# A change to a kernel

A Trainium2 kernel in raw Bass. Each change is traced through the code before it is run; then its result is given, and at the end why.

## The inputs

From the reference program:

~~~python
kernel_name = 'mk_conv_preact_d1_conv_nchw2048_r2_a66e94'
_drawn_inputs = setup_inputs
def setup_inputs(seed: int=0):
    np.random.seed(seed)
    _w = jnp.asarray
    def _rec_inputs():
        import jax
        import jax.numpy as jnp
        _gk = jax.random.key(seed)
        x = -9.26e-05 + 0.9999 * jax.random.normal(jax.random.fold_in(_gk, 1), (4, 1024, 48, 48), jnp.float32)
        return x
    x = _rec_inputs()
    def _L0_conv_setup():
        import jax, jax.numpy as jnp
        import numpy as np
        N, C, H, WD = (4, 1024, 48, 48)
        KH = 9
        key = jax.random.key(seed)
        k1, k2, k3 = jax.random.split(key, 3)
        fea = jax.random.normal(k1, (N, C, H, WD), dtype=jnp.float32)
        W = jax.random.normal(k2, (C, C, KH, 1), dtype=jnp.float32) * 0.01
        b = jax.random.normal(k3, (C,), dtype=jnp.float32) * 0.01
        return {'fea': fea, 'W': W, 'b': b}
    _L0_conv_all = _L0_conv_setup()
    _L0_conv_in = {k: v for k, v in _L0_conv_all.items() if k in ('W', 'b')}
    del _L0_conv_all
    return {'x': x, 'L0_conv_W': _L0_conv_in['W'], 'L0_conv_b': _L0_conv_in['b']}
def setup_inputs(seed=0):
    import zlib
    import numpy as np
    out = dict(_drawn_inputs(seed))
    spreads = {}
    factors = {'L0_conv_b': 8.0}
    for name, (base, spread) in spreads.items():
        noise = np.random.default_rng([zlib.crc32(name.encode()), seed]).standard_normal(out[name].shape)
        drawn = base * np.exp(spread * noise) if base else spread * noise
        out[name] = jnp.asarray(drawn.astype(out[name].dtype))
    for name, factor in factors.items():
        out[name] = (out[name] * factor).astype(out[name].dtype)
    return out
~~~

## The kernel

This version passes the check below. Lines that stand in the diff are not repeated here, as marked.

~~~python
from contextlib import ExitStack
import numpy as np
import concourse.bass as bass
from concourse import mybir
from concourse.alu_op_type import AluOpType as ALU
F32 = mybir.dt.float32
# ... lines 7 to 32 stand in the diff
        def sem(name):
# ... lines 34 to 45 stand in the diff
        delta = sb("delta", [P, K * NI])
        spread = sb("spread", [P, K * NI])
        gn_mean = sb("gn_mean", [P, K * NI])
        gn_var = sb("gn_var", [P, K * NI])
        gn_root = sb("gn_root", [P, K * NI])
        gn_std = sb("gn_std", [P, K * NI])
# ... lines 52 to 71 stand in the diff
        stats_done = sem("stats_done")
        const_ready = sem("const_ready")
        bn_step = sem("bn_step")
        moments_ready = sem("moments_ready")
        mean_summed = sem("mean_summed")
        spread_ready = sem("spread_ready")
# ... lines 78 to 95 stand in the diff
        def _(sp):
# ... lines 97 to 223 stand in the diff
            dve.wait_ge(bn_step, 1)
            for q in range(0, P, GN_GROUP):
                dve.memset(group_avg[q:q + GN_GROUP, q:q + GN_GROUP], 1.0 / GN_GROUP)
# ... lines 227 to 234 stand in the diff
                    channel_stats((d_ring, x_ring)[g % 2], g, range(c * TC, (c + 1) * TC)).then_inc(stats_done, 1)
# ... lines 236 to 243 stand in the diff
                if k >= 1:
                    channel_moments(k - 1)
# ... lines 246 to 261 stand in the diff
            dve.scalar_tensor_tensor(out=delta[:, :], in0=spread[:, :], scalar=-0.5, in1=gn_var[:, :],
                                     op0=ALU.mult, op1=ALU.mult).then_inc(bn_step, 1)
# ... lines 264 to 390 stand in the diff
    ins = [nc.dram_tensor(name, a.shape, F32, kind="ExternalInput").ap() for name, a in arrays.items()]
    down_rows = nc.dram_tensor("down_rows", x_rows.shape, F32, kind="Internal").ap()
# ... lines 393 to 396 stand in the diff
~~~

## The check

Each version is built for the chip and then run in the instruction-level simulator with its race detector on. The run must end, and the outputs must be finite and agree with the reference within bounds. A version can fail by a data race, a semaphore race, a deadlock, NaN or inf, wrong values, a read of memory that it has not written, or a refusal by the build. The simulator fills memory that was never written with NaN and refuses most reads of bytes that still belong to an earlier tile. The race detector takes semaphore waits and drains, with what follows from them, as order. Queue order serves between TensorE's matmuls and transposes, except in the row-tile case below; on another engine it does not order a compute instruction's write after an earlier compute instruction's read, whatever the distance. It also counts as data races, when nothing orders them, two engines on one PSUM bank and 32-partition quadrant, reads included; two matmuls from different row tiles of one tiling mode into one bank and quadrant; and two Pool instructions in which different Q7 cores both read or both write the same 16 partitions, the cores being counted from each operand's start partition. A wait on an engine's compute instruction covers its earlier compute instructions. Most reads of SBUF or PSUM bytes last written under another tensor's name are refused, padding included.

## Change 1, to the kernel above

~~~diff
--- before.py
+++ after.py
@@ -7,26 +7,51 @@
 F32R = mybir.dt.float32r
 ACT = mybir.ActivationFunctionType
 P = 128
-SLOTS = 8
+K = 8
+KB = 4
+C = 1024
+H = 48
+NI = 4
+WIDTH = 48
+COLS = NI * WIDTH
+CHUNKS = 3
+W16 = WIDTH // CHUNKS
+Q = 64
+HALF = 512
+B32 = 32
+QUADS = 4
 GN_GROUP = 32
 GN_EPS = 1e-5
+BN_DIM = 6
+RING = 8
+GROUPS = H // RING
+LAST = GROUPS - 1
 STAT_CHUNKS = 4
-DVE_LO = 3
-WAVE = 5
-BN_DIM = 6
+TC = K // STAT_CHUNKS
+ROWS = H - 1
+STEPS = CHUNKS * ROWS * 2
+DOWN = CHUNKS * ROWS
+JOBS = STEPS + 1
+XN_SLOTS = 4
+ACT_QUADS = 2
+BANKS = 8
+W_TILES = 16
+W_POOL = 13
+XN_AHEAD = 2
+SLOT_AT = ((0, 0), (0, 1), (P, 1), (P, 0))
+PAIR_AT = ((0, 2), (0, 1), (1, 2), (P, 1))
+def row_of(i):
+    step = i // CHUNKS
+    return step + 1 if step < ROWS else 2 * ROWS - 1 - step
+def blocks_of(j):
+    return ((j + 1) % 2, j % 2)
+def first_done(i):
+    return 2 * i + 1
+def second_done(i):
+    return 2 * i + 2
+def members(j):
+    return [i for i in (j - 1, j) if 0 <= i < STEPS]
 def build(nc, x_rows, w_t, bias, down_rows, out_rows):
-    H, _, row_elems = x_rows.shape
-    K = w_t.shape[0]
-    C = w_t.shape[2]
-    NI = 4
-    COLS = row_elems // K
-    WIDTH = COLS // NI
-    GROUPS = H // SLOTS
-    STEPS = 2 * (H - 1)
-    TC = K // STAT_CHUNKS
-    LAST = GROUPS - 1
-    assert GROUPS % 2 == 0 and K == SLOTS
-    assert H % SLOTS == 0 and STEPS % 2 == 0 and C == K * P and 2 * COLS <= 512
     with ExitStack() as ctx:
         def sb(name, shape, dt=F32):
             return ctx.enter_context(nc.sbuf_tensor(name, shape, dt))
@@ -34,12 +59,12 @@
             return ctx.enter_context(nc.semaphore(name))
         w_hi = sb("w_hi", [P, K, C], F32R)
         w_lo = sb("w_lo", [P, K, C], F32R)
-        carry = sb("carry", [P, 2, K, 2, COLS], F32R)
-        xn = sb("xn", [P, 2, K * COLS])
-        x_ring = sb("x_ring", [P, SLOTS, K * COLS])
-        d_ring = sb("d_ring", [P, SLOTS, K * COLS])
-        work = sb("work", [P, K * COLS])
-        summed = sb("summed", [P, 2, COLS])
+        st_hi = sb("st_hi", [P, K, 2 * P], F32R)
+        st_lo = sb("st_lo", [P, K, 2 * P], F32R)
+        x_ring = sb("x_ring", [P, RING, K * COLS])
+        d_ring = sb("d_ring", [P, RING, K * COLS])
+        xn = sb("xn", [P, XN_SLOTS, K * Q])
+        turn = sb("turn", [P, 3 * HALF])
         bias_sb = sb("bias_sb", [P, K])
         group_avg = sb("group_avg", [P, P])
         moments = sb("moments", [P, K * NI, 2])
@@ -52,20 +77,59 @@
         gn_rstd = sb("gn_rstd", [P, K * NI])
         eps = sb("eps", [P, 1])
         table_probe = sb("table_probe", [P, 1])
-        bank = [ctx.enter_context(nc.psum_tensor(f"bank{m}", [P, 512], F32)) for m in range(K)]
-        bn = work[:, 0:K * NI * GROUPS * BN_DIM].rearrange("p (c s) -> p c s", c=K * NI)
-        act_part = work[:, :].rearrange("p (m c) -> p m c", m=K)
-        def tile(ring, slot, k):
-            return ring[:, slot, k * COLS:(k + 1) * COLS]
-        w_raw = [d_ring[:, k + 1, 0:C] for k in range(K - 1)] + [xn[:, 0, 0:C]]
+        bank = [ctx.enter_context(nc.psum_tensor(f"bank{b}", [P, HALF], F32)) for b in range(BANKS)]
+        blocks = turn[:, 0:ACT_QUADS * P]
+        channels = [turn[:, (1 + t) * HALF:(2 + t) * HALF].rearrange("p (k c) -> p k c", k=KB) for t in range(2)]
+        bn = turn[:, 0:K * NI * GROUPS * BN_DIM].rearrange("p (c s) -> p c s", c=K * NI)
+        raw_area = d_ring[:, 1:RING, :].rearrange("p r e -> p (r e)")
+        w_raw = [raw_area[:, t * HALF:(t + 1) * HALF] for t in range(W_TILES)]
+        def w_place(t):
+            o, n = divmod(t, K)
+            return o, KB * blocks_of(o)[n // KB] + n % KB
+        def w_order(o, k):
+            b = blocks_of(o).index(k // KB)
+            return K * o + KB * b + k % KB
+        def w_cols(w, o, k):
+            return w[:, k, o * HALF:(o + 1) * HALF]
+        def stat_cols(ring, i):
+            return ring[:, :, i * WIDTH:(i + 1) * WIDTH]
+        def x_chunk(h, c, k0=0, k1=K):
+            row = x_ring[:, h % RING, :].rearrange("p (k n w) -> p k n w", k=K, n=NI)
+            return row[:, k0:k1, :, c * W16:(c + 1) * W16]
+        def d_chunk(h, c, k0=0, k1=K):
+            row = d_ring[:, h % RING, :].rearrange("p (k c e) -> p k c e", k=K, c=CHUNKS)
+            return row[:, k0:k1, c, :]
+        def xn_chunk(i, k0=0, k1=K):
+            return xn[:, i % XN_SLOTS, :].rearrange("p (k e) -> p k e", k=K)[:, k0:k1, :]
         def by_image(ap):
-            return ap.rearrange("p (n w) -> p n w", w=WIDTH)
-        def spread_over_width(table, k):
-            return table[:, k * NI:(k + 1) * NI].unsqueeze(2).broadcast_to([P, NI, WIDTH])
+            return ap.rearrange("p k (n w) -> p k n w", n=NI)
+        def table(t, k0=0, k1=K):
+            v = t[:, :].rearrange("p (k n) -> p k n", k=K)[:, k0:k1, :]
+            return v.unsqueeze(3).broadcast_to([P, k1 - k0, NI, W16])
+        def slot(st, i, k0, k1):
+            base, parity = SLOT_AT[i % 4]
+            return st[:, k0:k1, base:base + P].rearrange("p k (c s) -> p k c s", s=2)[:, :, :, parity]
+        def stationary(st, j, k):
+            if len(members(j)) == 1:
+                return slot(st, members(j)[0], k, k + 1).rearrange("p k c -> p (k c)")
+            base, step = PAIR_AT[j % 4]
+            return st[:, k, base:base + P] if step == 1 else st[:, k, base:base + 2 * P - base:2]
+        def source(t, q, u):
+            return t[q * B32:(q + 1) * B32, u * P:(u + 1) * P].rearrange("p (k a) -> p k a", k=KB)
+        def target(j, q, u):
+            return channels[j % 2][u * B32:(u + 1) * B32, :, q * B32:(q + 1) * B32]
+        def used(j):
+            return Q * len(members(j))
+        def product_of(j, i):
+            if j % 2 == 0:
+                half = 1 if SLOT_AT[i % 4][0] and len(members(j)) == 2 else 0
+                return channels[j % 2][:, :, half * Q:(half + 1) * Q]
+            parity = SLOT_AT[i % 4][1]
+            return channels[j % 2].rearrange("p k (c s) -> p k c s", s=2)[:, :, :, parity]
         stat_loaded = [[sem(f"stat_loaded{a}_{c}") for c in range(STAT_CHUNKS)] for a in range(2)]
         last_loaded = [sem(f"last_loaded{k}") for k in range(K)]
         bias_loaded = sem("bias_loaded")
-        w_loaded = [sem(f"w_loaded{k}") for k in range(K)]
+        w_loaded = [sem(f"w_loaded{t}") for t in range(W_TILES)]
         w_hi_ready = sem("w_hi_ready")
         w_lo_ready = sem("w_lo_ready")
         w_lo_rest_ready = sem("w_lo_rest_ready")
@@ -78,18 +142,24 @@
         var_summed = sem("var_summed")
         std_ready = sem("std_ready")
         gn_ready = sem("gn_ready")
-        x_loaded = [sem(f"x_loaded{j}") for j in range(SLOTS)]
-        d_loaded = [sem(f"d_loaded{j}") for j in range(SLOTS)]
-        d_stored = [sem(f"d_stored{j}") for j in range(SLOTS)]
-        out_stored = [sem(f"out_stored{j}") for j in range(SLOTS)]
+        first_centred = sem("first_centred")
+        first_row = sem("first_row")
+        first_hi = sem("first_hi")
+        first_lo = sem("first_lo")
+        x_loaded = [sem(f"x_loaded{j}") for j in range(RING)]
+        d_loaded = [sem(f"d_loaded{j}") for j in range(RING)]
+        d_stored = [sem(f"d_stored{j}") for j in range(RING)]
+        out_stored = [sem(f"out_stored{j}") for j in range(RING)]
         centred = sem("centred")
         xn_ready = sem("xn_ready")
-        psum_ready = sem("psum_ready")
-        act_ready = sem("act_ready")
-        sum_ready = sem("sum_ready")
-        row_ready = sem("row_ready")
+        acc_ready = sem("acc_ready")
+        blocks_ready = sem("blocks_ready")
+        blocks_moved = sem("blocks_moved")
+        direct_done = sem("direct_done")
+        rectified = sem("rectified")
+        y_ready = sem("y_ready")
         hi_ready = sem("hi_ready")
-        carry_ready = sem("carry_ready")
+        lo_ready = sem("lo_ready")
         out_ready = sem("out_ready")
         block = ctx.enter_context(nc.Block())
         @block.sync
@@ -97,127 +167,139 @@
             for g in range(LAST):
                 area = g % 2
                 ring = (d_ring, x_ring)[area]
-                h0 = H - SLOTS * (g + 1)
+                h0 = H - RING * (g + 1)
                 for c in range(STAT_CHUNKS):
                     if g >= 2:
                         sp.wait_ge(stats_done, (g - 2) * STAT_CHUNKS + c + 1)
                     cols = slice(c * TC * COLS, (c + 1) * TC * COLS)
                     sp.dma_start(ring[:, :, cols],
-                                 x_rows[h0:h0 + SLOTS, :, cols].rearrange("h p e -> p h e")
+                                 x_rows[h0:h0 + RING, :, cols].rearrange("h p e -> p h e")
                                  ).then_inc(stat_loaded[area][c], 16)
             for k in range(K):
                 if k % TC == 0:
                     sp.wait_ge(stats_done, (LAST - 2) * STAT_CHUNKS + k // TC + 1)
                 cols = slice(k * COLS, (k + 1) * COLS)
-                sp.dma_start(x_ring[:, :, cols], x_rows[0:SLOTS, :, cols].rearrange("h p e -> p h e")
+                sp.dma_start(x_ring[:, :, cols], x_rows[0:RING, :, cols].rearrange("h p e -> p h e")
                              ).then_inc(last_loaded[k], 16)
             sp.wait_ge(stats_done, LAST * STAT_CHUNKS)
-            for k in range(K):
-                sp.dma_start(w_raw[k], w_t[k]).then_inc(w_loaded[k], 16)
-            def down_row(g, j):
-                h = SLOTS * g + j
-                sp.wait_ge(xn_ready, K * h)
-                sp.dma_start(x_ring[:, j, :], x_rows[bass.ds(h + SLOTS, 1), :, :].rearrange("o p e -> p (o e)")
-                             ).then_inc(x_loaded[j], 16)
-                sp.wait_ge(row_ready, K * h + K)
-                sp.dma_start(down_rows[bass.ds(h, 1), :, :].rearrange("o p e -> p (o e)"), d_ring[:, j, :]
-                             ).then_inc(d_stored[j], 16)
-            sp.wait_ge(row_ready, K)
-            with sp.Fori(0, GROUPS - 1) as g:
-                for j in range(SLOTS):
-                    down_row(g, j)
-            def up_row(back, j, load_x, load_d):
-                done = SLOTS * back + SLOTS - j
-                h = (back * -SLOTS) + (H - SLOTS + j)
-                sp.wait_ge(out_ready, K * done)
-                sp.dma_start(out_rows[bass.ds(h, 1), :, :].rearrange("o p e -> p (o e)"), x_ring[:, j, :]
-                             ).then_inc(out_stored[j], 16)
-                if load_d:
-                    sp.wait_ge(d_stored[j], 16 * (GROUPS - 1))
-                    sp.dma_start(d_ring[:, j, :],
-                                 down_rows[bass.ds(h - SLOTS, 1), :, :].rearrange("o p e -> p (o e)")
-                                 ).then_inc(d_loaded[j], 16)
-                if load_x:
-                    above = (j + 1) % SLOTS
-                    stored = back + 1 if j < SLOTS - 1 else back
-                    sp.wait_ge(out_stored[above], 16 * stored)
-                    sp.dma_start(x_ring[:, above, :],
-                                 x_rows[bass.ds(h + 1 - SLOTS, 1), :, :].rearrange("o p e -> p (o e)")
-                                 ).then_inc(x_loaded[above], 16)
-            for j in reversed(range(SLOTS)):
-                up_row(0, j, j < SLOTS - 1, True)
-            with sp.Fori(1, GROUPS - 1) as back:
-                for j in reversed(range(SLOTS)):
-                    up_row(back, j, True, True)
-            for j in reversed(range(1, SLOTS)):
-                up_row(GROUPS - 1, j, j == SLOTS - 1, False)
-            for k in range(K):
-                sp.wait_ge(out_ready, K * (H - 1) + k + 1)
-                sp.dma_start(out_rows[0, :, k * COLS:(k + 1) * COLS], tile(x_ring, 0, k)).then_inc(out_stored[0], 16)
-            sp.wait_ge(out_stored[0], 16 * (GROUPS - 1 + K))
-            for j in range(1, SLOTS):
-                sp.wait_ge(out_stored[j], 16 * GROUPS)
+            for t in range(W_TILES):
+                o, k = w_place(t)
+                sp.dma_start(w_raw[t], w_t[k, :, o * HALF:(o + 1) * HALF]
+                             ).then_inc(w_loaded[t], 16)
+            sp.wait_ge(first_row, 4)
+            sp.dma_start(down_rows[0, :, :], d_ring[:, 0, :]).then_inc(d_stored[0], 16)
+            sp.dma_start(x_ring[:, 0, :], x_rows[RING, :, :]).then_inc(x_loaded[0], 16)
+            for h in range(1, H - RING):
+                sp.wait_ge(y_ready, second_done(CHUNKS * h - 1))
+                sp.dma_start(down_rows[h, :, :], d_ring[:, h % RING, :]).then_inc(d_stored[h % RING], 16)
+                sp.dma_start(x_ring[:, h % RING, :], x_rows[h + RING, :, :]).then_inc(x_loaded[h % RING], 16)
+            for h in reversed(range(H)):
+                sp.wait_ge(out_ready, CHUNKS * (H - h))
+                sp.dma_start(out_rows[h, :, :], x_ring[:, h % RING, :]).then_inc(out_stored[h % RING], 16)
+                if h >= RING:
+                    sp.wait_ge(d_stored[h % RING], 16 * LAST)
+                    sp.dma_start(d_ring[:, h % RING, :], down_rows[h - RING, :, :]).then_inc(d_loaded[h % RING], 16)
+                above = h + 1
+                if RING <= above < H:
+                    sp.wait_ge(out_stored[above % RING], 16 * ((H - 1 - above) // RING + 1))
+                    sp.dma_start(x_ring[:, above % RING, :], x_rows[above - RING, :, :]
+                                 ).then_inc(x_loaded[above % RING], 16)
+            for r in range(RING):
+                sp.wait_ge(out_stored[r], 16 * GROUPS)
         @block.gpsimd
         def _(pool):
-            for k in range(K - DVE_LO):
-                pool.wait_ge(w_hi_ready, k + 1)
-                pool.tensor_tensor(w_lo[:, k, :], w_raw[k], w_hi[:, k, :].bitcast(F32),
+            for t in range(W_POOL):
+                o, k = w_place(t)
+                pool.wait_ge(w_hi_ready, t + 1)
+                pool.tensor_tensor(w_cols(w_lo, o, k), w_raw[t], w_cols(w_hi, o, k).bitcast(F32),
                                    ALU.subtract).then_inc(w_lo_ready, 1)
             pool.wait_ge(gn_ready, 1)
-            def normalise(g, j, reloaded, reused):
-                h = SLOTS * g + j
-                if reloaded:
-                    pool.wait_ge(x_loaded[j], 16 * g)
-                for k in range(K):
-                    if reused:
-                        pool.wait_ge(row_ready, K * (h - 2) + k + 1)
-                    dst = by_image(tile(xn, j % 2, k))
-                    pool.tensor_tensor(dst, by_image(tile(x_ring, j, k)), spread_over_width(gn_mean, k),
-                                       ALU.subtract).then_inc(centred, 1)
-                    pool.wait_ge(centred, K * (h - 1) + k + 1)
-                    pool.tensor_tensor(dst, dst, spread_over_width(gn_rstd, k), ALU.mult).then_inc(xn_ready, 1)
-            for j in range(1, SLOTS):
-                if j == 2:
-                    pool.wait_ge(w_lo_rest_ready, DVE_LO)
-                normalise(0, j, False, j > 2)
-            with pool.Fori(1, GROUPS) as g:
-                for j in range(SLOTS):
-                    normalise(g, j, True, True)
-            def output(back, j, loaded, made=carry_ready):
-                done = SLOTS * back + SLOTS - j
-                if loaded:
-                    pool.wait_ge(x_loaded[j], 16 * (GROUPS - 1 + back))
-                for k in range(K):
-                    pool.wait_ge(made, K * (H - 2 + done) + k + 1)
-                    pool.tensor_tensor(tile(x_ring, j, k), tile(x_ring, j, k), tile(d_ring, j, k),
-                                       ALU.add).then_inc(out_ready, 1)
-            for j in reversed(range(SLOTS)):
-                output(0, j, False)
-            with pool.Fori(1, GROUPS - 1) as back:
-                for j in reversed(range(SLOTS)):
-                    output(back, j, True)
-            for j in reversed(range(1, SLOTS)):
-                output(GROUPS - 1, j, True)
-            output(GROUPS - 1, 0, True, row_ready)
+            def normalise(i):
+                h, c = row_of(i), i % CHUNKS
+                if h >= RING:
+                    pool.wait_ge(x_loaded[h % RING], 16 * (h // RING))
+                if i >= XN_SLOTS:
+                    pool.wait_ge(y_ready, second_done(i - XN_SLOTS))
+                dst = by_image(xn_chunk(i))
+                pool.tensor_tensor(dst, x_chunk(h, c), table(gn_mean), ALU.subtract).then_inc(centred, 1)
+                pool.wait_ge(centred, i + 1)
+                pool.tensor_tensor(dst, dst, table(gn_rstd), ALU.mult).then_inc(xn_ready, 1)
+            def output(i):
+                h, c = row_of(i), i % CHUNKS
+                if h < H - RING:
+                    pool.wait_ge(x_loaded[h % RING], 16 * (LAST + (H - 1 - h) // RING))
+                if i >= STEPS - CHUNKS:
+                    pool.wait_ge(y_ready, second_done(i))
+                pool.tensor_tensor(x_chunk(h, c), x_chunk(h, c), by_image(d_chunk(h, c)), ALU.add).then_inc(out_ready, 1)
+            def split_lo(j, i):
+                b = j % 2
+                pool.wait_ge(hi_ready, first_done(i) if i == j else second_done(i))
+                pool.tensor_tensor(slot(st_lo, i + CHUNKS, b * KB, (b + 1) * KB),
+                                  d_chunk(row_of(i), i % CHUNKS, b * KB, (b + 1) * KB),
+                                  slot(st_hi, i + CHUNKS, b * KB, (b + 1) * KB).bitcast(F32),
+                                  ALU.subtract).then_inc(lo_ready, 1)
+            for i in range(XN_AHEAD):
+                normalise(i)
+            for j in range(JOBS):
+                for i in members(j):
+                    if i < STEPS - CHUNKS:
+                        split_lo(j, i)
+                if j + XN_AHEAD < DOWN:
+                    normalise(j + XN_AHEAD)
+                if DOWN - CHUNKS <= j - 1:
+                    output(j - 1)
         @block.scalar
         def _(act):
             act.dma_start(bias_sb[:, :], bias).then_inc(bias_loaded, 16)
+            def w_round(t):
+                o, k = w_place(t)
+                act.wait_ge(w_loaded[t], 16)
+                act.activation(w_cols(w_hi, o, k), w_raw[t], ACT.Copy).then_inc(w_hi_ready, 1)
+            def first_split(n, c, k0, k1):
+                act.wait_ge(first_row, n + 1)
+                act.activation(slot(st_hi, c, k0, k1), d_chunk(0, c, k0, k1), ACT.Copy).then_inc(first_hi, 1)
             act.wait_ge(const_ready, 1)
             act.activation(table_probe[:, :], eps[:, 0:1], ACT.Sqrt)
-            for k in range(2):
-                act.wait_ge(w_loaded[k], 16)
-                act.activation(w_hi[:, k, :], w_raw[k], ACT.Copy).then_inc(w_hi_ready, 1)
+            for t in range(3):
+                w_round(t)
             act.wait_ge(var_summed, 1)
-            act.activation(gn_std[:, :], bank[1][:, 0:K * NI], ACT.Sqrt, bias=eps[:, 0:1]).then_inc(std_ready, 1)
-            for k in range(2, K):
-                act.wait_ge(w_loaded[k], 16)
-                act.activation(w_hi[:, k, :], w_raw[k], ACT.Copy).then_inc(w_hi_ready, 1)
+            act.activation(gn_std[:, :], bank[7][:, 0:K * NI], ACT.Sqrt, bias=eps[:, 0:1]).then_inc(std_ready, 1)
+            for t in range(3, K):
+                w_round(t)
+            first_split(0, 0, KB, K)
+            first_split(1, 0, 0, KB)
+            for t in range(K, K + 3):
+                w_round(t)
+            first_split(2, 1, 0, K)
+            for t in range(K + 3, W_TILES):
+                w_round(t)
+            first_split(3, 2, 0, K)
             act.wait_ge(bias_loaded, 16)
-            with act.Fori(0, STEPS) as s:
-                for m in range(K):
-                    act.wait_ge(psum_ready, K * s + m + 1)
-                    act.activation(act_part[:, m, :], bank[m][:, COLS:2 * COLS], ACT.Identity,
-                                   bias=bias_sb[:, m:m + 1]).then_inc(act_ready, 1)
+            def move_blocks(j):
+                act.wait_ge(blocks_ready, j + 1)
+                for u in range(ACT_QUADS):
+                    for q in range(used(j) // B32):
+                        final = act.activation(target(j, q, u), source(blocks, q, u), ACT.Copy)
+                final.then_inc(blocks_moved, 1)
+            def rectify(j):
+                act.wait_ge(blocks_moved, j + 1)
+                act.wait_ge(direct_done, j + 1)
+                for kk in range(KB):
+                    k = (j % 2) * KB + kk
+                    cols = channels[j % 2][:, kk, 0:used(j)]
+                    final = act.activation(cols, cols, ACT.Relu, bias=bias_sb[:, k:k + 1])
+                final.then_inc(rectified, 1)
+            def split_hi(j, i):
+                b = j % 2
+                act.wait_ge(y_ready, first_done(i) if i == j else second_done(i))
+                act.activation(slot(st_hi, i + CHUNKS, b * KB, (b + 1) * KB),
+                               d_chunk(row_of(i), i % CHUNKS, b * KB, (b + 1) * KB), ACT.Copy).then_inc(hi_ready, 1)
+            for j in range(JOBS):
+                move_blocks(j)
+                rectify(j)
+                for i in members(j):
+                    if i < STEPS - CHUNKS:
+                        split_hi(j, i)
         @block.vector
         def _(dve):
             dve.memset(group_avg[:, :], 0.0).then_inc(bn_step, 1)
@@ -227,8 +309,8 @@
             dve.memset(eps[:, :], GN_EPS).then_inc(const_ready, 1)
             def channel_stats(ring, g, tiles):
                 for i in range(tiles.start * NI, tiles.stop * NI):
-                    last = dve.bn_stats(bn[:, i, g * BN_DIM:(g + 1) * BN_DIM], ring[:, :, i * WIDTH:(i + 1) * WIDTH])
-                return last
+                    final = dve.bn_stats(bn[:, i, g * BN_DIM:(g + 1) * BN_DIM], stat_cols(ring, i))
+                return final
             for g in range(LAST):
                 for c in range(STAT_CHUNKS):
                     dve.wait_ge(stat_loaded[g % 2][c], 16 * (g // 2 + 1))
@@ -236,8 +318,8 @@
             def channel_moments(k):
                 dve.wait_ge(stats_done, LAST * STAT_CHUNKS + k + 1)
                 for i in range(k * NI, (k + 1) * NI):
-                    last = dve.bn_aggr(moments[:, i, :], bn[:, i, :])
-                last.then_inc(moments_ready, 1)
+                    final = dve.bn_aggr(moments[:, i, :], bn[:, i, :])
+                final.then_inc(moments_ready, 1)
             for k in range(K):
                 dve.wait_ge(last_loaded[k], 16)
                 channel_stats(x_ring, LAST, range(k, k + 1)).then_inc(stats_done, 1)
@@ -246,16 +328,16 @@
             channel_moments(K - 1)
             dve.wait_ge(mean_summed, 1)
             dve.wait_ge(moments_ready, K)
-            dve.tensor_tensor(delta[:, :], moments[:, :, 0], bank[0][:, 0:K * NI], ALU.subtract).then_inc(bn_step, 1)
+            dve.tensor_tensor(delta[:, :], moments[:, :, 0], bank[6][:, 0:K * NI], ALU.subtract).then_inc(bn_step, 1)
             dve.wait_ge(bn_step, 2)
             dve.tensor_tensor(spread[:, :], delta[:, :], delta[:, :], ALU.mult).then_inc(bn_step, 1)
             dve.wait_ge(bn_step, 3)
             dve.tensor_tensor(spread[:, :], spread[:, :], moments[:, :, 1], ALU.add).then_inc(spread_ready, 1)
-            dve.tensor_copy(gn_mean[:, :], bank[0][:, 0:K * NI]).then_inc(bn_step, 1)
+            dve.tensor_copy(gn_mean[:, :], bank[6][:, 0:K * NI]).then_inc(bn_step, 1)
             dve.wait_ge(var_summed, 1)
             dve.wait_ge(std_ready, 1)
             dve.reciprocal(gn_root[:, :], gn_std[:, :]).then_inc(bn_step, 1)
-            dve.tensor_scalar(gn_var[:, :], bank[1][:, 0:K * NI], GN_EPS, None, ALU.add).then_inc(bn_step, 1)
+            dve.tensor_scalar(gn_var[:, :], bank[7][:, 0:K * NI], GN_EPS, None, ALU.add).then_inc(bn_step, 1)
             dve.wait_ge(bn_step, 5)
             dve.tensor_tensor(spread[:, :], gn_root[:, :], gn_root[:, :], ALU.mult).then_inc(bn_step, 1)
             dve.wait_ge(bn_step, 7)
@@ -264,127 +346,113 @@
             dve.wait_ge(bn_step, 8)
             dve.scalar_tensor_tensor(out=gn_rstd[:, :], in0=delta[:, :], scalar=1.5, in1=gn_root[:, :],
                                      op0=ALU.add, op1=ALU.mult).then_inc(gn_ready, 1)
-            def split(row, parity, j, m):
-                dve.wait_ge(row_ready, K * row + m + 1)
-                dve.tensor_copy(carry[:, parity, m, 0, :], tile(d_ring, j, m)).then_inc(hi_ready, 1)
-                dve.wait_ge(hi_ready, K * row + m + 1)
-                dve.tensor_tensor(carry[:, parity, m, 1, :], tile(d_ring, j, m),
-                                  carry[:, parity, m, 0, :].bitcast(F32), ALU.subtract).then_inc(carry_ready, 1)
+            def first_normalise(n, c, k0, k1):
+                dst = by_image(d_chunk(0, c, k0, k1))
+                dve.tensor_tensor(dst, x_chunk(0, c, k0, k1), table(gn_mean, k0, k1), ALU.subtract
+                                  ).then_inc(first_centred, 1)
+                dve.wait_ge(first_centred, n + 1)
+                dve.tensor_tensor(dst, dst, table(gn_rstd, k0, k1), ALU.mult).then_inc(first_row, 1)
+            def first_split(n, c, k0, k1):
+                dve.wait_ge(first_hi, n + 1)
+                dve.tensor_tensor(slot(st_lo, c, k0, k1), d_chunk(0, c, k0, k1),
+                                  slot(st_hi, c, k0, k1).bitcast(F32), ALU.subtract).then_inc(first_lo, 1)
             dve.wait_ge(gn_ready, 1)
-            for m in range(K):
-                for i in range(m * NI, (m + 1) * NI):
-                    cols = slice(i * WIDTH, (i + 1) * WIDTH)
-                    last = dve.tensor_scalar(d_ring[:, 0, cols], x_ring[:, 0, cols], gn_mean[:, i:i + 1],
-                                             gn_rstd[:, i:i + 1], ALU.subtract, ALU.mult)
-                last.then_inc(row_ready, 1)
-                split(0, 0, 0, m)
-            for k in range(K - DVE_LO, K):
-                dve.wait_ge(w_hi_ready, k + 1)
-                dve.tensor_tensor(w_lo[:, k, :], w_raw[k], w_hi[:, k, :].bitcast(F32),
+            first_normalise(0, 0, KB, K)
+            first_normalise(1, 0, 0, KB)
+            first_split(0, 0, KB, K)
+            first_split(1, 0, 0, KB)
+            first_normalise(2, 1, 0, K)
+            first_normalise(3, 2, 0, K)
+            first_split(2, 1, 0, K)
+            for t in range(W_POOL, W_TILES):
+                o, k = w_place(t)
+                dve.wait_ge(w_hi_ready, t + 1)
+                dve.tensor_tensor(w_cols(w_lo, o, k), w_raw[t], w_cols(w_hi, o, k).bitcast(F32),
                                   ALU.subtract).then_inc(w_lo_rest_ready, 1)
-            def tile_of(ring, slot):
-                return lambda m: tile(ring, slot, m)
-            def row_tiles(row, j, parity, addend, xn_before=None, last=False):
-                for m in range(K):
-                    n = K * (row - 1) + m
-                    dve.wait_ge(act_ready, n + 1)
-                    dve.tensor_tensor(summed[:, m % 2, :], bank[m][:, 0:COLS], act_part[:, m, :],
-                                      ALU.add).then_inc(sum_ready, 1)
-                    dve.wait_ge(sum_ready, n + 1)
-                    if xn_before is not None:
-                        dve.wait_ge(xn_ready, xn_before + m + 1)
-                    dve.scalar_tensor_tensor(out=tile(d_ring, j, m), in0=summed[:, m % 2, :], scalar=0.0,
-                                             in1=addend(m), op0=ALU.max, op1=ALU.add).then_inc(row_ready, 1)
-                    if not last:
-                        split(row, parity, j, m)
-            def down_row(g, j, reused):
-                h = SLOTS * g + j
-                if reused:
-                    dve.wait_ge(d_stored[j], 16 * g)
-                row_tiles(h, j, j % 2, tile_of(xn, j % 2), K * (h - 1))
-            for j in range(1, SLOTS):
-                down_row(0, j, False)
-            with dve.Fori(1, GROUPS) as g:
-                for j in range(SLOTS):
-                    down_row(g, j, True)
-            def up_row(back, j, loaded, last=False):
-                row = H - 1 + SLOTS * back + SLOTS - 1 - j
-                if loaded:
-                    dve.wait_ge(d_loaded[j], 16 * back)
-                row_tiles(row, j, j % 2, tile_of(d_ring, j), last=last)
-            for j in reversed(range(SLOTS - 1)):
-                up_row(0, j, False)
-            with dve.Fori(1, GROUPS - 1) as back:
-                for j in reversed(range(SLOTS)):
-                    up_row(back, j, True)
-            for j in reversed(range(1, SLOTS)):
-                up_row(GROUPS - 1, j, True)
-            up_row(GROUPS - 1, 0, True, last=True)
+            first_split(3, 2, 0, K)
+            def turn_blocks(j):
+                dve.wait_ge(acc_ready, j + 1)
+                dve.transpose(blocks[0:used(j), :], bank[j % BANKS][0:used(j), 0:ACT_QUADS * P]).then_inc(blocks_ready, 1)
+                if j >= 2:
+                    dve.wait_ge(y_ready, first_done(j - 2))
+                for u in range(ACT_QUADS, QUADS):
+                    for q in range(used(j) // B32):
+                        final = dve.transpose(target(j, q, u), source(bank[j % BANKS], q, u))
+                final.then_inc(direct_done, 1)
+            def make_half(j, i):
+                h, c, b = row_of(i), i % CHUNKS, j % 2
+                here = d_chunk(h, c, b * KB, (b + 1) * KB)
+                if i < DOWN:
+                    dve.wait_ge(xn_ready, i + 1)
+                    if h >= RING:
+                        dve.wait_ge(d_stored[h % RING], 16 * (h // RING))
+                    addend = xn_chunk(i, b * KB, (b + 1) * KB)
+                else:
+                    if h < H - RING:
+                        dve.wait_ge(d_loaded[h % RING], 16 * ((H - 1 - h) // RING))
+                    addend = here
+                dve.tensor_tensor(here, product_of(j, i), addend, ALU.add).then_inc(y_ready, 1)
+            for j in range(JOBS):
+                turn_blocks(j)
+                dve.wait_ge(rectified, j + 1)
+                for i in members(j):
+                    make_half(j, i)
         @block.tensor
         def _(pe):
             pe.wait_ge(const_ready, 1)
             pe.wait_ge(moments_ready, K)
-            pe.matmul(bank[0][:, 0:K * NI], group_avg[:, :], moments[:, :, 0],
+            pe.matmul(bank[6][:, 0:K * NI], group_avg[:, :], moments[:, :, 0],
                       start=True, stop=True).then_inc(mean_summed, 1)
             pe.wait_ge(spread_ready, 1)
-            pe.matmul(bank[1][:, 0:K * NI], group_avg[:, :], spread[:, :],
+            pe.matmul(bank[7][:, 0:K * NI], group_avg[:, :], spread[:, :],
                       start=True, stop=True).then_inc(var_summed, 1)
-            def product(parity, m, k):
-                out_cols = slice(m * P, (m + 1) * P)
-                pe.matmul(bank[m][:, 0:2 * COLS], w_hi[:, k, out_cols],
-                          carry[:, parity, k, :, :].rearrange("p s c -> p (s c)"), start=(k == 0), stop=False)
-                last = pe.matmul(bank[m][:, 0:COLS], w_lo[:, k, out_cols], carry[:, parity, k, 0, :],
-                                 start=False, stop=(k == K - 1))
-                if k == K - 1:
-                    last.then_inc(psum_ready, 1)
-            for k in range(K - DVE_LO):
-                pe.wait_ge(w_lo_ready, k + 1)
-                pe.wait_ge(carry_ready, k + 1)
-                for m in range(K):
-                    product(0, m, k)
-            pe.wait_ge(w_lo_rest_ready, DVE_LO)
-            pe.wait_ge(carry_ready, K)
-            for m in range(K):
-                for k in range(K - DVE_LO, K):
-                    product(0, m, k)
-            for t in range(WAVE):
-                pe.wait_ge(carry_ready, K + t + 1)
-                for m in range(t):
-                    product(1, m, t)
-                for k in range(t + 1):
-                    product(1, t, k)
-            pe.wait_ge(carry_ready, 2 * K)
-            for m in range(WAVE):
-                for k in range(WAVE, K):
-                    product(1, m, k)
-            for m in range(WAVE, K):
-                for k in range(K):
-                    product(1, m, k)
-            with pe.Fori(1, STEPS // 2) as pair:
-                for parity in range(2):
-                    done = K * (2 * pair + parity)
-                    pe.wait_ge(carry_ready, done + K - 2)
-                    for k in range(K - 2):
-                        product(parity, 0, k)
-                    pe.wait_ge(carry_ready, done + K - 1)
-                    product(parity, 0, K - 2)
-                    for k in range(K - 1):
-                        product(parity, 1, k)
-                    pe.wait_ge(carry_ready, done + K)
-                    product(parity, 0, K - 1)
-                    product(parity, 1, K - 1)
-                    for m in range(2, K):
-                        for k in range(K):
-                            product(parity, m, k)
+            def wait_w(ready, rest, o, k):
+                t = w_order(o, k)
+                if rest is None or t < W_POOL:
+                    pe.wait_ge(ready, t + 1)
+                else:
+                    pe.wait_ge(rest, t - W_POOL + 1)
+            def wait_split(ready, first, j, n):
+                if j == 0 and n in (0, KB):
+                    pe.wait_ge(first, 1 + n // KB)
+                elif j in (1, 2) and n == 0:
+                    pe.wait_ge(first, 2 + j)
+                elif j >= CHUNKS and j < STEPS:
+                    if n == 0:
+                        pe.wait_ge(ready, first_done(j - CHUNKS))
+                    elif n == KB:
+                        pe.wait_ge(ready, second_done(j - CHUNKS))
+            for j in range(JOBS):
+                o = j % 2
+                out = bank[j % BANKS][0:used(j), :]
+                if j >= BANKS:
+                    pe.wait_ge(direct_done, j - BANKS + 1)
+                for n in range(K):
+                    k = KB * blocks_of(j)[n // KB] + n % KB
+                    final = n == K - 1
+                    wait_split(hi_ready, first_hi, j, n)
+                    if j < 2:
+                        wait_w(w_hi_ready, None, o, k)
+                    pe.matmul(out, stationary(st_hi, j, k), w_cols(w_hi, o, k), start=(n == 0), stop=False)
+                    if j < 2:
+                        wait_w(w_lo_ready, w_lo_rest_ready, o, k)
+                    pe.matmul(out, stationary(st_hi, j, k), w_cols(w_lo, o, k), start=False, stop=False)
+                    wait_split(lo_ready, first_lo, j, n)
+                    last = pe.matmul(out, stationary(st_lo, j, k), w_cols(w_hi, o, k), start=False, stop=final)
+                    if final:
+                        last.then_inc(acc_ready, 1)
 def kernel(x, L0_conv_W, L0_conv_b):
     import concourse.bacc as bacc
     from concourse.bass_utils import run_bass_kernel_spmd
     x, w, b = np.asarray(x), np.asarray(L0_conv_W), np.asarray(L0_conv_b)
-    N, C, H, W = x.shape
-    K = C // P
+    N, C_, H_, W = x.shape
     tap = (w.shape[2] - 1) // 2
-    x_rows = np.ascontiguousarray(x.reshape(N, K, P, H, W).transpose(3, 2, 1, 0, 4)).reshape(H, P, K * N * W)
-    w_t = np.ascontiguousarray(w[:, :, tap, 0].T).reshape(K, P, C)
+    def by_quadrant(a):
+        lead = a.shape[:-1]
+        split = a.reshape(lead + (2, KB, QUADS, B32))
+        return np.ascontiguousarray(np.swapaxes(split, -3, -2)).reshape(lead + (C_,))
+    x_rows = np.ascontiguousarray(x.reshape(N, K, P, H_, W).transpose(3, 2, 1, 0, 4)).reshape(H_, P, K * N * W)
+    w_t = by_quadrant(w[:, :, tap, 0].T).reshape(K, P, C_)
     bias = np.ascontiguousarray(b.reshape(K, P).T)
     nc = bacc.Bacc("TRN2", target_bir_lowering=False, num_devices=1)
     arrays = {"x_rows": x_rows, "w_t": w_t, "bias": bias}
@@ -393,4 +461,4 @@
     out_rows = nc.dram_tensor("out_rows", x_rows.shape, F32, kind="ExternalOutput").ap()
     build(nc, *ins, down_rows, out_rows)
     got = run_bass_kernel_spmd(nc, [arrays], core_ids=[0]).results[0]["out_rows"]
-    return np.ascontiguousarray(got.reshape(H, P, K, N, W).transpose(3, 2, 1, 0, 4)).reshape(N, C, H, W)
+    return np.ascontiguousarray(got.reshape(H_, P, K, N, W).transpose(3, 2, 1, 0, 4)).reshape(N, C_, H_, W)
~~~

### Trace

1. Hunks in order.
- Constants: K=8, CHUNKS=3, STEPS=282, DOWN=141, JOBS=283, with helpers `row_of`, `blocks_of`, `first_done`, `second_done`, `members`.
- Buffers: `carry`, `work`, `summed` go. `st_hi`, `st_lo`, `turn` come, `xn` gets 4 slots, and there are 8 banks. `bn` moves into `turn`, `w_raw` into `d_ring` rows 1 up.
- Semaphores: `w_loaded` by 16, `first_*`, `acc_ready`, `blocks_ready`, `blocks_moved`, `direct_done`, `rectified`, `y_ready`, `lo_ready`.
- SP: unrolled row stores and loads. Pool: `w_lo` for 13 tiles, normalise, output, `split_lo`. ACT: rounding, block moves, Relu, `split_hi`. DVE: statistics banks 6/7, first row, transposes, `make_half`. PE: jobs with the state stationary. Host: `by_quadrant` on the weights.

2. Space per partition: w 65536, st 16384, rings 98304, xn 8192, turn 6144, or 194560 bytes, plus about 2 KiB of small tables. That is under roughly 208 KiB by more than 5 KiB. `bn` needs 32·6·6=1152 of 1536 elements. `w_raw` needs 8192 of 10752.

3. Is the job algebra right? Job j makes output half j%2 for items j-1 and j. Slots 0..3 sit at even low, odd low, odd high, even high columns. Pair j%4=0 reads even columns (slot 0, then slot 3), 1 reads columns 0:128 (slots 0/1 interleaved), 2 reads odd (1, then 2), 3 reads 128:256 (3 even, 2 odd). `product_of` gives half 1 to base-P slots on even j and the parity on odd j, which agrees. Job 0 and job 282 (item 281, slot 1) have one member: half 0, 64 rows.

4. Channel order. `by_quadrant` puts channel half·512+k·128+u·32+a at column u·128+k·32+a. `source(…, q, u)` is 32 tokens by 4 blocks of 32; `target` is partitions u·32.., columns q·32... VectorE's transpose works on independent 32x32 blocks, as the Trainium skill's VectorE page states, so the direct path lands at [a, k, token]. The `blocks` path transposes in place, then ACT moves quadrant q to u. Bias column (j%2)·4+kk is the same channel block.

5. Weight tiles. `w_place(0)` gives o=0, k=4, and `w_order(0,4)`=0. Job 0 waits w_hi and w_lo up to 8; job 1 goes up to 16, with t≥13 on `w_lo_rest_ready` up to 3. Could `make_half` overwrite `w_raw`? Row 1 holds t 0..2, covered by job 0's waits through `acc_ready`. Row 3 also holds t=8, and rows 5 and 6 hold t up to 15, but those rows are written long after job 1. Row 0 is outside the raw area.

6. Count of `y_ready`: job 0 adds one, each later job two. Item i's first half is number 2i+1 and its second 2i+2, as the helpers say. `hi_ready` and `lo_ready` count alike. PE job j waits `first_done(j - CHUNKS)` at n=0: item j-3's first half is block (j-3)%2=(j+1)%2, which is `blocks_of(j)[0]`. Item j-1 needs 2j-6, smaller than 2j-5. At n=4 it waits 2j-4. Job 282 relies on job 281's wait. Jobs 0, 1, 2 use `first_hi`/`first_lo` 1, 2, 3, 4, matching the order (0, high block), (0, low block), 1, 2.

7. Is a stationary slot overwritten under a reader? `split_hi(i,i)` writes slot (i+3)%4, which is item i-1's, last read in job i. It waits `y_ready` 2i+1, which stands behind `acc_ready` i+1. `split_lo` follows `hi_ready`. Job i+1 reads slots i and i+1, whose elements are disjoint, though strides interleave.

8. `turn` reuse. ACT's `move_blocks(j)` waits `blocks_ready`, issued by DVE after `make_half(j-1)`, so readers of job j-2 are covered. DVE's direct transposes wait `first_done(j - 2)` explicitly. `blocks` is rewritten after DVE waited `rectified` j, which stands after ACT's moves. Rectify waits both `blocks_moved` and `direct_done`.

9. PSUM. PE job j takes bank j%8 and waits `direct_done` j-7, which follows both transposes. The next banks differ from the one DVE reads. Banks 6 and 7 held the statistics: DVE reads bank 7 only after `std_ready`, and jobs 6 and 7 stand behind the item chain. The PSUM page's collision rule is met, and each group starts with `start=(n == 0)` in its own bank.

10. Down rows. `y_ready` 6h closes row h before its store and before x[h+8] loads, since DVE waited `xn_ready` of that row. Row 8 waits `x_loaded[0]` 16 and `d_stored[0]` 16. Row 39 is the last store, making 5 per slot. `xn` slot reuse waits `second_done(i-4)`; at iteration j=2 that is item 0, finished in job 1, so no cycle. The in-place multiply waits `centred` i+1.

11. Up rows. Item 141 is row 46. Row 47's outputs are items 138..140, and 144 outputs give 3 per row. Row 39 needs `x_loaded` 96 and `d_loaded` 16. SP issues those at h=46 and h=47, after `out_stored` 16 and `d_stored` 80. The reload of a `d_ring` row waits for its outputs; Pool waited `hi_ready` `second_done(i)` before each, so ACT's reads are also past. Items 279..281 skip the split but take `wait_ge(y_ready, second_done(i))`. The final waits are 96 per slot.

12. Startup cycle? ACT rounds 3 tiles, takes the square root, rounds to 8, splits 0 and 1, then 3 more tiles, split 2, then the rest, split 3. DVE's splits wait only for those; tiles 13..15 come after DVE's `first_split(2)`, before `first_split(3)`. No backward wait appears. DVE overwriting `d_ring` row 0 after its `bn_stats` reads is closed by its own wait on `gn_ready`.

13. Operands. Tables and x chunks are partition plus 3 free dims; ACT and DVE moves start at 0/32/64/96; two-input operations all start at partition 0; outputs are 512 fp32, one bank; F32R operands are written as F32R. The single-member `rearrange("p k c -> p (k c)")` merges a size-1 dim and leaves 64 columns of step 2. The Trainium skill does not say how the builder treats that; the printed shape is well formed.

14. Forecast: the version should pass. The riskiest new access is the split into an interleaved stationary slot while PE runs ahead, closed by `act.wait_ge(y_ready, first_done(i) if i == j else second_done(i))`. Remaining doubt lies in builder acceptance of the 3-D transposes and stepped stationaries.

Verdict before the run: it passes the check (chance of passing: 85 in 100).

### Result

The version passed the check. It also gave the right result on a Trainium2 chip.

## Why change 1 passed

A near version failed with a data race:

~~~text
RaceCondition: Single-core race (core 0)
WRITE(turn) without proper synchronization with prior op READ(turn) which is DVE instruction #260, but this WRITE is only synchronized with DVE instructions through #259.
Prior Instruction I-8312 : DVE TensorTensor wait:S[xn_ready]>=1 out=[dt.float32@d_ring_set+1536:[[12288, 128], [192, 4], [1, 64]]] in=[dt.float32@turn_set+512:[[1152, 128], [128, 4], [1, 64]], dt.float32@xn_set:[[2048, 128], [1, 256]]] op=AluOpType.add  update:S[y_ready]++1
Current Instruction I-8315 : DVE StreamTranspose out=[dt.float32@turn_set+74240:[[1152, 32], [128, 4], [1, 32]]] in=[dt.float32@bank1_set+256:[[512, 32], [1, 128]]] 
~~~

From that version to this one (the hunks that bear on the fault; 2 others are left out):

~~~diff
--- before.py
+++ after.py
@@ -65,5 +65,5 @@
         d_ring = sb("d_ring", [P, RING, K * COLS])
         xn = sb("xn", [P, XN_SLOTS, K * Q])
-        turn = sb("turn", [P, max(2 * HALF, K * NI * GROUPS * BN_DIM)])
+        turn = sb("turn", [P, 3 * HALF])
         bias_sb = sb("bias_sb", [P, K])
         group_avg = sb("group_avg", [P, P])
@@ -80,5 +80,5 @@
         bank = [ctx.enter_context(nc.psum_tensor(f"bank{b}", [P, HALF], F32)) for b in range(BANKS)]
         blocks = turn[:, 0:ACT_QUADS * P]
-        channels = turn[:, HALF:2 * HALF].rearrange("p (k c) -> p k c", k=KB)
+        channels = [turn[:, (1 + t) * HALF:(2 + t) * HALF].rearrange("p (k c) -> p k c", k=KB) for t in range(2)]
         bn = turn[:, 0:K * NI * GROUPS * BN_DIM].rearrange("p (c s) -> p c s", c=K * NI)
         raw_area = d_ring[:, 1:RING, :].rearrange("p r e -> p (r e)")
@@ -117,14 +117,14 @@
         def source(t, q, u):
             return t[q * B32:(q + 1) * B32, u * P:(u + 1) * P].rearrange("p (k a) -> p k a", k=KB)
-        def target(q, u):
-            return channels[u * B32:(u + 1) * B32, :, q * B32:(q + 1) * B32]
+        def target(j, q, u):
+            return channels[j % 2][u * B32:(u + 1) * B32, :, q * B32:(q + 1) * B32]
         def used(j):
             return Q * len(members(j))
         def product_of(j, i):
             if j % 2 == 0:
-                half = members(j).index(i)
-                return channels[:, :, half * Q:(half + 1) * Q]
+                half = 1 if SLOT_AT[i % 4][0] and len(members(j)) == 2 else 0
+                return channels[j % 2][:, :, half * Q:(half + 1) * Q]
             parity = SLOT_AT[i % 4][1]
-            return channels.rearrange("p k (c s) -> p k c s", s=2)[:, :, :, parity]
+            return channels[j % 2].rearrange("p k (c s) -> p k c s", s=2)[:, :, :, parity]
         stat_loaded = [[sem(f"stat_loaded{a}_{c}") for c in range(STAT_CHUNKS)] for a in range(2)]
         last_loaded = [sem(f"last_loaded{k}") for k in range(K)]
@@ -374,7 +374,9 @@
                 dve.wait_ge(acc_ready, j + 1)
                 dve.transpose(blocks[0:used(j), :], bank[j % BANKS][0:used(j), 0:ACT_QUADS * P]).then_inc(blocks_ready, 1)
+                if j >= 2:
+                    dve.wait_ge(y_ready, first_done(j - 2))
                 for u in range(ACT_QUADS, QUADS):
                     for q in range(used(j) // B32):
-                        final = dve.transpose(target(q, u), source(bank[j % BANKS], q, u))
+                        final = dve.transpose(target(j, q, u), source(bank[j % BANKS], q, u))
                 final.then_inc(direct_done, 1)
             def make_half(j, i):
~~~

The easiest place to break is a VectorE read of the Relu result in `turn`, followed by the next job's VectorE transposes into it. The near version had one `channels` area. Its message pairs I-8312, the job 0 add reading turn+512, with I-8315, a job 1 transpose from bank1+256 to turn+74240. That is 64·1152+512, so partition 64 of the same columns. VectorE had synchronised only through #259, while the read is #260. By the stated check, queue order on this engine does not order a write after an earlier read.

Here `channels[j % 2]` puts job 1 in other columns. Job j therefore reuses what job j-2 read. `dve.wait_ge(y_ready, first_done(j - 2))` asks for 2j-3, exactly the total after job j-2 (1 at j=2, 3 at j=3). That order also seems to exist already: before job j, VectorE passed `rectified` j, behind `direct_done` j, whose increment comes later on VectorE than `make_half` of job j-2. The alternating buffer is therefore the essential part. The rule comes from the check and the message.

The near version's `members(j).index(i)` would also swap halves where j%4 is 0, since item j-1 then sits in the high slot. That was not run.

The trace in hindsight. The forecast was right. Step 8 decided it: it names the wait on `first_done(j - 2)` and the coverage of job j-2's readers, though it never computes 2j-3 or says that two buffers spare job j-1's readers. Step 14 ranks the stationary slot as riskiest, while the near run failed in `turn`.

Step 6 is false in "each later job two": job 282 has one member and adds one, so the total is 1+2·281+1 = 564, which equals `second_done(281)`. No wait is harmed.

The other counts recompute, among them 194560 bytes, 6h, 96 and 80. The pass settles step 13's open doubt about the one-member `rearrange` and step 14's about 3-D transposes and stepped stationaries. No step rested on left-out lines.

To carry over. When a VectorE instruction rewrites an SBUF scratch area that an earlier VectorE instruction read, find a completed wait that covers that read, or an explicit drain between the two. With alternating buffers, count the semaphore for the job that last used the same buffer.
